# A change to a kernel

A Trainium2 kernel in raw Bass. Each change is traced through the code before it is run; then its result is given, and at the end why.

## The inputs

From the reference program:

~~~python
kernel_name = 'mk_flamingo_gated_d2_seqx_r8_46d71f'
~~~

The reference program's inputs, by name, type and shape:

~~~text
x: float32 [8, 100, 256]
ctx_512: float32 [8, 1444, 64]
g_xattn: float32 [2]
g_ffn: float32 [2]
L0_xattn_Wq: float32 [256, 256]
L0_xattn_Wkv_expand: float32 [512, 64]
L0_xattn_Wout: float32 [256, 256]
L0_ffn_router_w: float32 [8, 256]
L0_ffn_gate_up_proj: float32 [8, 256, 1024]
L0_ffn_down_proj: float32 [8, 512, 256]
L0_ffn_shared_gate_w: float32 [256, 512]
L0_ffn_shared_up_w: float32 [256, 512]
L0_ffn_shared_down_w: float32 [512, 256]
L1_xattn_Wq: float32 [2048, 256]
L1_xattn_w_kc_q: float32 [16, 128, 192]
L1_xattn_w_kc_kv: float32 [16, 128, 64]
L1_xattn_W_qr: float32 [16, 192, 64]
L1_xattn_W_kr: float32 [16, 64, 64]
L1_xattn_Wo: float32 [256, 2048]
L1_ffn_ln1_w: float32 [256]
L1_ffn_ln2_w: float32 [256]
L1_ffn_Wq: float32 [256, 4096]
L1_ffn_Wk: float32 [256, 512]
L1_ffn_Wv: float32 [256, 512]
L1_ffn_Wo: float32 [4096, 256]
L1_ffn_Wr: float32 [256, 32]
L1_ffn_expert_bias: float32 [32]
L1_ffn_Wg: float32 [32, 256, 128]
L1_ffn_Wu: float32 [32, 256, 128]
L1_ffn_Wd: float32 [32, 128, 256]
L1_ffn_Wsg: float32 [256, 128]
L1_ffn_Wsu: float32 [256, 128]
L1_ffn_Wsd: float32 [128, 256]
~~~

## The kernel

This version passes the check below. Parts that the changes do not touch are left out, as marked.

~~~python
import concourse.bass as bass
from concourse import mybir
from contextlib import ExitStack
fp32 = mybir.dt.float32
fp32r = mybir.dt.float32r
bf16 = mybir.dt.bfloat16
u32 = mybir.dt.uint32
ALU = mybir.AluOpType
ACT = mybir.ActivationFunctionType
AX = mybir.AxisListType
def flamingo(nc, a, out, scratch):
    P = 128
    B, S, D = a["ctx_T"].shape[0], a["rope_q"].shape[2], a["xT"].shape[0]
    T = B * S
    NC = D // P
    HALF = T // 2
    HB = B // 2
    SK, DC = a["ctx_T"].shape[2], a["ctx_T"].shape[1] // 2
    EPS = 1e-5
    MASKED = -1e30
    HPC = 8
    HD0 = P // HPC
    E0 = a["L0_ffn_gate_up_proj"].shape[0]
    I0 = a["L0_ffn_down_proj"].shape[1]
    SL0 = I0 // P
    H1 = a["L1_xattn_w_kc_qT"].shape[1]
    QB = a["L1_xattn_w_kc_qT"].shape[2]
    QH = QB // 2
    KT = 12
    KP = -(-SK // KT)
    KL = SK - (KT - 1) * KP
    HQ = H1 * S
# ... lines 33 to 39 stand in the diff
    E1 = a["L1_ffn_Wg"].shape[0]
    U0 = B * NC
    SCALE0 = float(HD0) ** -0.5
    SCALE1 = float(P) ** -0.5
    ctx = ExitStack()
    with ctx:
        def sb(name, shape, dt=fp32, stack=ctx):
            return stack.enter_context(nc.sbuf_tensor(name, shape, dt))
        def sem(name):
            return ctx.enter_context(nc.semaphore(name))
        xT = sb("xT", [P, NC, T])
        hT = sb("hT", [P, NC, T])
        xc = sb("xc", [P, NC, T])
        sq = sb("sq", [P, NC, T])
        rstd = sb("rstd", [P, T])
        ident = sb("ident", [P, P])
        identb = sb("identb", [P, P], bf16)
        mean_w = sb("mean_w", [P, P])
        causal = sb("causal", [S, S], bf16)
        hmask = sb("hmask", [P, HPC])
        gates = sb("gates", [P, 4])
# ... lines 61 to 68 left out
        PS = ctx.enter_context(nc.psum_tensor("PS", [P, 8, 512], fp32))
# ... lines 70 to 80 left out
        att0 = dict(D=sb("d0", [S, 3, HPC, S], stack=st), P=sb("p0", [S, 2, HPC, S], stack=st),
                    T=sb("pt0", [S, 2, HPC, S], stack=st), mx=sb("mx0", [S, 2, HPC], stack=st),
# ... lines 83 to 122 left out
        kcosN = sb("kcosN", [KP, KT, DC], stack=st)
        ksinN = sb("ksinN", [KP, KT, DC], stack=st)
        kvn = sb("kvn", [KP, 2, KT, DC], stack=st)
        kvs = rstd[0:KP, 0:KT * DC].rearrange("p (t d) -> p t d", d=DC)
# ... lines 127 to 129 left out
        wqrT = sb("wqrT", [DC, 2, HI, 2, QH], stack=st2)
        wkrT = sb("wkrT", [DC, 2, HI, 2, DC], stack=st2)
        wohT = sb("wohT", [P, 2, HI, D], stack=st2)
        kckv = sb("kckv", [P, 2, HI, DC], stack=st2)
        wp = sb("wp", [QH, H1, 2, P], stack=st2)
        ropeq = sb("ropeq", [QH, 4, S], stack=st2)
        qhk = sb("qhk", [P, 2, HALF], stack=st2)
        qlo = sb("qlo", [P, 2, HALF], fp32r, stack=st2)
        rp = sb("rp", [QH, 2, 4, HALF], stack=st2)
        rr = sb("rr", [QH, 2, 2, HALF], stack=st2)
        st2.close()
        st3 = ExitStack()
        kth = sb("kth", [P, 2, SK], fp32r, stack=st3)
        kl2 = sb("kl2", [DC + 2, 2, SK], fp32r, stack=st3)
        qm2 = sb("qm2", [DC + 2, 2, HQ], fp32r, stack=st3)
        prob = sb("prob", [KP, RING, 2, GC], stack=st3)
        ones = sb("ones", [KP, DC], stack=st3)
        keep = sb("keep", [DC + 2, 1], stack=st3)
        mx3 = sb("mx3", [P, MT, 3], stack=st3)
        nmx = sb("nmx", [P, MT], stack=st3)
        nmh = sb("nmh", [MT, P], fp32r, stack=st3)
# ... lines 151 to 157 stand in the diff
        st = ExitStack()
        h1 = sb("h1", [P, NC, T], stack=st)
        R = sb("R", [P, NC, T], stack=st)
        rope2 = sb("rope2", [P, 2, S], stack=st)
        st2 = ExitStack()
        kr = sb("kr", [P, G2, T], stack=st2)
        v2 = sb("v2", [S, B, G2 * P], stack=st2)
        wq2 = sb("wq2", [P, NC, HG * P], stack=st2)
        wo2 = sb("wo2", [P, HG, D], stack=st2)
        st3 = ExitStack()
        wk2 = sb("wk2", [P, NC, G2 * P], stack=st3)
        wv2 = sb("wv2", [P, NC, G2 * P], stack=st3)
        ksw = sb("ksw", [P, G2, T], stack=st3)
        tk = sb("tk", [P, G2, T], stack=st3)
        st3.close()
        st3 = ExitStack()
        q2 = sb("q2", [P, B, HG, S], stack=st3)
        qsw = sb("qsw", [P, 2, HALF], stack=st3)
        qt = sb("qt", [P, 2, HALF], stack=st3)
        vg = sb("vg", [S, B, P], stack=st3)
        o2 = sb("o2", [P, HG, B, S], stack=st3)
        att2 = dict(D=sb("d2", [S, 3, HG, S], stack=st3), P=sb("p2", [S, 2, HG, S], stack=st3),
                    T=sb("pt2", [S, 2, HG, S], stack=st3), mx=sb("mx2", [S, 2, HG], stack=st3),
# ... lines 181 to 194 left out
        stage = sem("stage")
        ld_x, ld_in, ld_small = sem("ld_x"), sem("ld_in"), sem("ld_small")
        made = sem("made")
        gate_s = sem("gate_s")
        NORMS = ("n0", "n1", "n2", "n3", "r0", "r1")
        ns = {k: sem(f"norm_{k}") for k in ("mean", "xc", "sq", "var", "sd", "rs")}
        p0 = {k: sem(f"l0_{k}") for k in ("q", "qe", "k", "v", "kx", "o", "vz")}
        ATT = ("s", "mx", "sub", "exp", "sum", "rec", "norm", "t", "pte", "pv", "pve")
        at = {k: sem(f"att_{k}") for k in ATT}
        RTR = ("lg", "lge", "top", "sig", "wt", "t", "te", "st", "x")
        ro0 = {k: sem(f"ro0_{k}") for k in RTR}
        ro2 = {k: sem(f"ro2_{k}") for k in RTR}
        def moe_sems(tag):
            s = {k: sem(f"{tag}_{k}") for k in ("gu", "sg", "act", "ah", "al", "d", "whi", "wlo", "hm", "hh", "hl")}
            s["ld"] = [sem(f"{tag}_ld{i}") for i in range(4)]
            s["sc"] = [sem(f"{tag}_sc{i}") for i in range(2)]
            return s
        ms0, ms1 = moe_sems("m0"), moe_sems("m1")
        ms1["aw"] = sem("m1_aw")
        ms0["aw"] = ms0["act"]
        xa = {k: sem(f"xa_{k}") for k in ("rope", "f", "fe", "fd", "qh", "qhe", "qb", "rp", "rr", "qp",
# ... lines 216 to 222 stand in the diff
        block = ctx.enter_context(nc.Block())
        ENG = 5
        def end_stage(eng, turn):
            eng.drain().then_inc(stage, 1)
            eng.wait_ge(stage, turn * ENG)
        ST_N0, ST_PROJ0, ST_ATT0, ST_OUT0, ST_N1, ST_RT0, ST_MOE0, ST_RES0, ST_N2 = range(1, 10)
        NA = H1 // HI
        ST_XA, ST_XB = ST_N2 + 1, ST_N2 + 2
        ST_N3 = ST_XB + 1
        ST_R0, ST_KV = ST_N3 + 1, ST_N3 + 2
        ST_F, ST_R1 = ST_KV + 1, ST_KV + 2
# ... lines 234 to 245 stand in the diff
        def half(h):
            return slice(h * HALF, (h + 1) * HALF)
        def toks(b):
            return slice(b * S, (b + 1) * S)
        @block.sync
        def _(sp):
            for c in range(NC):
                sp.dma_start(xT[:, c, :], a["xT"].rearrange("(c p) t -> c p t", p=P)[c]).then_inc(ld_x, 16)
            sp.dma_start(wq0T[:], a["L0_xattn_WqT"].rearrange("(c p) o -> p c o", p=P)).then_inc(ld_in, 16)
            sp.dma_start(c0T[:], a["ctx0T"]).then_inc(ld_in, 16)
            sp.dma_start(wkv0T[:], a["L0_xattn_WkvT"]).then_inc(ld_in, 16)
            sp.dma_start(wo0T[:], a["L0_xattn_WoutT"].rearrange("(c p) o -> p c o", p=P)).then_inc(ld_in, 16)
            sp.dma_start(rwT[:], a["L0_ffn_router_wT"].rearrange("(c p) o -> p c o", p=P)).then_inc(ld_in, 16)
            sp.dma_start(graw[:, 0:2], a["g_xattn"].rearrange("(o n) -> o n", o=1).to_broadcast([P, 2])).then_inc(ld_small, 16)
            sp.dma_start(graw[:, 2:4], a["g_ffn"].rearrange("(o n) -> o n", o=1).to_broadcast([P, 2])).then_inc(ld_small, 16)
            with nc.allow_non_contiguous_dma(reason="two weights a partition"):
                for n, w in enumerate(("L1_ffn_ln1_w", "L1_ffn_ln2_w")):
                    sp.dma_start(ln_w[:, n, :], a[w].rearrange("(c p) -> p c", p=P)).then_inc(ld_small, 16)
            sp.dma_start(wr[:], a["L1_ffn_Wr"].rearrange("(c p) e -> p c e", p=P)).then_inc(ld_small, 16)
            sp.dma_start(ebias[:], a["L1_ffn_expert_bias"].rearrange("(o n) -> o n", o=1).to_broadcast([S, E1])).then_inc(ld_small, 16)
            for t in range(ST_N0, ST_N1):
# ... lines 267 to 271 left out
            def load_slice(m, ms, v, slot, first, gate, up, down, weighted=False, halves=False):
# ... lines 273 to 277 left out
                ld = ms["ld"][slot]
                sp.dma_start(m["wf"][:, slot, 0:2, :], gate).then_inc(ld, 16)
                sp.dma_start(m["wf"][:, slot, 2:4, :], up).then_inc(ld, 16)
                if halves:
                    sp.dma_start(m["wf"][:, slot, 4, :], down[:, 0, :]).then_inc(ld, 16)
                    sp.dma_start(m["wf"][:, slot, 5, :], down[:, 1, :]).then_inc(ld, 16)
                else:
                    sp.dma_start(m["wf"][:, slot, 4:6, :], down).then_inc(ld, 16)
            gu0 = a["L0_ffn_gate_up_proj"].rearrange("e (c p) n -> e p c n", p=P)
            dn0 = a["L0_ffn_down_proj"].rearrange("e (j p) (m n) -> e j p m n", p=P, n=P)
            def load0(it, first):
                for j in range(2 * SL0):
                    ex = it * 2 + j // SL0
                    k = j % SL0
                    if k == 0:
                        load_scale(ex, j // SL0, first)
                    if not (first and j < 4):
                        load_slice0(ex, it * 2 * SL0 + j, j, False)
            def load_scale(ex, slot, first):
                if not first:
                    sp.wait_ge(ms0["hm"], ex - 1)
                sp.dma_start(m0["sc"][:, slot, :], scratch[bass.ds(ex, 1), :].to_broadcast([P, T])).then_inc(ms0["sc"][slot], 16)
            def load_slice0(ex, v, j, first):
                k = j % SL0
                load_slice(m0, ms0, v, j % 4, first,
                           gu0[ex, :, :, k * P:(k + 1) * P], gu0[ex, :, :, I0 + k * P:I0 + (k + 1) * P], dn0[ex, k])
# ... lines 304 to 336 left out
                sp.dma_start(krt[:], a["ctx_T"][b]).then_inc(xb["ldt"], 16)
                sp.dma_start(ksw1[:], a["ctx_Tswap"][b]).then_inc(xb["ldt"], 16)
            def load_values(b):
                sp.dma_start(kvn[:, b % 2], a["ctx_N"][b]).then_inc(xb["ldn"], 16)
                sp.dma_start(kvs, a["ctx_Nswap"][b]).then_inc(xb["ldn"], 16)
            for tab, src in ((kcosT, "rope_kcosT"), (ksinT, "rope_ksinT"), (kcosN, "rope_kcosN"), (ksinN, "rope_ksinN")):
                sp.dma_start(tab[:], a[src]).then_inc(xb["tab"], 16)
            load_turned(0)
            load_values(0)
            for t in range(2, NA):
                sp.wait_ge(xa["f"], (t - 1) * HI)
                load_folds(t)
            for t in range(2, NA):
                sp.wait_ge(xa["qb"], (t - 1) * (2 * HI))
                load_queries(t)
            end_stage(sp, ST_XA)
            for b in range(-1, B):
                if b + 2 < B:
                    sp.wait_ge(xb["kl"], 3 * (b + 2))
                    load_turned(b + 2)
# ... lines 357 to 363 stand in the diff
                    for r, src in ((DC, nmh), (DC + 1, nml)):
                        row = qm2.bitcast(fp32)[r:r + 1, (b + 1) % 2, :]
                        body, tail = src.bitcast(fp32)[0:MT - 1, :], src.bitcast(fp32)[MT - 1:MT, MT * P - HQ:P]
                        sp.dma_start(row[:, 0:(MT - 1) * P].rearrange("o (m n) -> o m n", n=P), body).then_inc(xb["qm"], 16)
                        sp.dma_start(row[:, (MT - 1) * P:HQ], tail).then_inc(xb["qm"], 16)
            end_stage(sp, ST_XB)
            sp.dma_start(wk2[:], a["L1_ffn_Wk"].rearrange("(c p) n -> p c n", p=P)).then_inc(fs["ldk"], 16)
            sp.dma_start(wv2[:], a["L1_ffn_Wv"].rearrange("(c p) n -> p c n", p=P)).then_inc(fs["ldk"], 16)
            for n in range(2):
                sp.dma_start(rope2[:, n, :], a["rope_f"][n]).then_inc(fs["tab"], 16)
            wq2_d = a["L1_ffn_Wq"].rearrange("(c p) n -> p c n", p=P)
            wo2_d = a["L1_ffn_Wo"].rearrange("(g h p) n -> g p h n", p=P, h=HG)
            def load_wq2(t):
                sp.dma_start(wq2[:], wq2_d[:, :, bass.ds(t * (HG * P), HG * P)]).then_inc(fs["ldq"], 16)
            def load_wo2(t):
                sp.dma_start(wo2[:], wo2_d[t]).then_inc(fs["ldo"], 16)
            load_wq2(0)
            load_wo2(0)
            for t in range(ST_N3, ST_KV + 1):
                end_stage(sp, t)
# ... lines 384 to 419 left out
        def _(pool):
# ... lines 421 to 429 left out
            pool.affine_select(out=ident[:], in_=ident[:], compare_op=ALU.not_equal, fill=1.0, base=0,
                               pattern=[[-1, P]], channel_multiplier=1).then_inc(made, 1)
            pool.affine_select(out=causal[:], in_=causal[:], compare_op=ALU.is_ge, fill=MASKED, base=0,
                               pattern=[[-1, S]], channel_multiplier=1).then_inc(made, 1)
            pool.affine_select(out=hmask[:], in_=hmask[:], compare_op=ALU.is_ge, fill=0.0, base=0,
                               pattern=[[-HD0, HPC]], channel_multiplier=1).then_inc(made, 1)
            pool.wait_ge(made, 10)
            pool.affine_select(out=hmask[:], in_=hmask[:], compare_op=ALU.is_ge, fill=0.0, base=HD0 - 1,
# ... lines 438 to 453 left out
            def expand_values(u):
                b, c = u // NC, u % NC
                if u >= 4:
                    pool.wait_ge(at["pv"], u - 3)
# ... lines 458 to 473 left out
            def low_weights(m, ms, v, slot, first):
# ... lines 475 to 477 left out
                pool.tensor_tensor(m["wl"][:, slot], m["wf"][:, slot], m["wh"][:, slot].bitcast(fp32),
                                   ALU.subtract).then_inc(ms["wlo"], 1)
            def scaled_low(ex, slot, first):
                pool.wait_ge(ms0["hh"], ex + 1)
                if not first:
                    pool.wait_ge(ms0["gu"], (ex - 1) * (2 * SL0))
                pool.tensor_tensor(moe0["hl"][:, slot], moe0["hs"][:], moe0["hh"][:, slot].bitcast(fp32),
# ... lines 485 to 500 left out
            def rotate_turned(b, n):
                g, k = n // 3, n % 3
                cols = slice(SEG[g][0], SEG[g][0] + SEG[g][1])
# ... lines 504 to 539 left out
            pool.affine_select(out=keep[:], in_=keep[:], compare_op=ALU.is_ge, fill=0.0, base=DC - 1,
                               pattern=[[0, 1]], channel_multiplier=-1).then_inc(xb["z"], 1)
            pool.wait_ge(xb["z"], 3)
            def add_probabilities(b, s):
                n, t, i = b * SP_ + s, s % KT, b * 2 + s // KT
                if t == 0 or ADDS[t] is None:
                    return
                pool.wait_ge(xb["ex"], n + 1)
                if t == 1:
                    if i >= 1:
                        pool.wait_ge(xb["ad"], 3 * i)
                    pool.tensor_tensor(accp, prob[:, (n - 1) % RING], prob[:, n % RING], ALU.add).then_inc(xb["ap"], 1)
                else:
                    pool.wait_ge(xb["ap"], 8 * i + ADDS[t] - 1)
                    pool.tensor_tensor(accp, accp, prob[:, n % RING], ALU.add).then_inc(xb["ap"], 1)
            for n in range(9):
                rotate_turned(1, n)
            for b in range(B):
                turns = iter(range(9))
                for s in range(SP_):
# ... lines 560 to 563 left out
                    if b + 2 < B:
                        for _ in range({12: 2, 15: 2, 17: 1, 19: 2, 21: 1, 23: 1}.get(s, 0)):
                            rotate_turned(b + 2, next(turns))
# ... lines 567 to 595 left out
        def _(act):
            act.wait_ge(ld_small, 96)
            act.activation(gates[:], graw[:], ACT.Tanh).then_inc(gate_s, 1)
            def norm(t, src):
                s, n = ns, 2 * NORMS.index(t)
                for h in range(2):
# ... lines 602 to 606 left out
                    act.activation(sq[:, :, half(h)], inp[:, :, half(h)], ACT.Square).then_inc(s["sq"], 1)
# ... lines 608 to 612 left out
            for c in range(NC):
                for h in range(2):
                    act.wait_ge(p0["q"], c * 2 + h + 1)
                    act.activation(q0T[:, c, half(h)], PS[:, c * 2 + h, 0:HALF], ACT.Copy).then_inc(p0["qe"], 1)
            for b in range(0, B, 2):
                act.wait_ge(p0["v"], b // 2 + 1)
                act.activation(v0[:, b:b + 2, :], PS[0:S, b // 2, :].rearrange("p (b n) -> p b n", b=2),
                               ACT.Copy)
# ... lines 621 to 624 left out
            def keep_transposed(m, n0, u):
                act.wait_ge(at["t"], n0 + u + 1)
                if u >= 2:
                    act.wait_ge(at["pv"], n0 + u - 1)
                act.activation(m["T"][:, u % 2].rearrange("p (k h) s -> p k (h s)", k=2), PS[0:S, 4:6, 0:4 * S],
                               ACT.Copy).then_inc(at["pte"], 1)
            def keep0(u):
                act.wait_ge(at["pv"], u + 1)
                act.activation(o0T[:, u % NC, toks(u // NC)], PS[:, 6 + u % 2, 0:S], ACT.Copy).then_inc(at["pve"], 1)
# ... lines 634 to 644 left out
            def high_weights(m, ms, v, slot, turn, first, each):
                act.wait_ge(ms["ld"][slot], turn * each)
                if not first:
                    act.wait_ge(ms["d"], 2 * v - 6)
                act.activation(m["wh"][:, slot], m["wf"][:, slot], ACT.Copy).then_inc(ms["whi"], 1)
# ... lines 650 to 652 left out
            for h in range(2):
                act.wait_ge(ro0["t"], h + 1)
                act.activation(rT0[:, half(h)], PS[0:E0, 2 + h, 0:HALF], ACT.Copy).then_inc(ro0["te"], 1)
# ... lines 656 to 661 left out
            def high_act(m, ms, n, k, first, ready="aw"):
# ... lines 663 to 665 left out
                act.activation(m["ah"][:, k % 4], m["act"][:, k % 4], ACT.Copy).then_inc(ms["ah"], 1)
# ... lines 667 to 677 left out
            def scaled_high(ex, slot, first):
                act.wait_ge(ms0["hm"], ex + 1)
                if not first:
                    act.wait_ge(ms0["gu"], (ex - 1) * (2 * SL0))
                act.activation(moe0["hh"][:, slot], moe0["hs"][:], ACT.Copy).then_inc(ms0["hh"], 1)
# ... lines 683 to 698 left out
            for h in range(H1):
                act.wait_ge(xa["f"], h + 1)
                act.activation(wp[:, h].rearrange("p c n -> p (c n)"), PS[0:QH, 4 + 2 * (h % 2), 0:2 * P], ACT.Copy).then_inc(xa["fe"], 1)
            for s in range(2 * H1 + 3):
                if s < 2 * H1:
# ... lines 704 to 706 left out
                    act.activation(qhk[:, s % 2], PS[:, s % 2, 0:HALF], ACT.Copy).then_inc(xa["qhe"], 1)
                u = s - 3
                if u >= 0:
                    act.wait_ge(xa["qp"], u + 1)
                    dst = qs[:, (u % 2) * HB:(u % 2) * HB + HB, u // 2, :]
                    act.activation(dst[0:DC], PS[0:DC, 6 + u % 2, 0:HALF].rearrange("p (b s) -> p b s", s=S), ACT.Copy).then_inc(xa["qhi"], 1)
                    if u >= 2:
                        act.wait_ge(xa["qst"], u - 1)
                    act.activation(qlo[DC:P, u % 2], PS[DC:P, 6 + u % 2, 0:HALF], ACT.Copy).then_inc(xa["qlo"], 1)
            end_stage(act, ST_XA)
            def high_keys(b, g):
                cols = slice(SEG[g][0], SEG[g][0] + SEG[g][1])
                act.wait_ge(xb["rot"], 9 * b + 3 * g + 3)
                if b >= 2:
                    act.wait_ge(xb["s"], SP_ * (b - 1))
                act.activation(kth[:, b % 2, cols], krt[:, cols], ACT.Copy).then_inc(xb["kth"], 1)
            def high_queries(b):
                if b >= 2:
                    act.wait_ge(xb["s"], SP_ * (b - 1))
                if b == 0:
                    act.wait_ge(xb["z"], 3)
                act.activation(qm2[:, b % 2], qs[0:DC + 2, b].rearrange("p h s -> p (h s)"), ACT.Copy,
                               scale=keep[:, 0:1]).then_inc(xb["q2"], 1)
            def probabilities(b, s):
                n, k = b * SP_ + s, key_rows(s % KT)
                act.wait_ge(xb["s"], n + 1)
# ... lines 733 to 768 stand in the diff
            norm("r0", hT)
            end_stage(act, ST_R0)
            H = P // 2
            for n in range(2 * G2):
                act.wait_ge(fs["k"], n + 1)
                for lo, hi in ((slice(0, H), slice(H, P)), (slice(H, P), slice(0, H))):
                    act.activation(ksw[lo, n // 2, half(n % 2)], PS[hi, n, 0:HALF], ACT.Copy).then_inc(fs["kw"], 1)
            for b in range(B):
                act.wait_ge(fs["v"], b + 1)
                act.activation(v2[:, b, :], PS[0:S, b, :], ACT.Copy)
            end_stage(act, ST_KV)
            def swap_queries(it, n):
                act.wait_ge(fs["q"], it * (2 * HG) + n + 1)
                if n >= 2:
                    act.wait_ge(fs["qs"], it * (2 * HG) + n - 1)
                act.activation(qsw[0:H, n % 2], PS[H:P, QBANK[n], 0:HALF], ACT.Copy).then_inc(fs["qw"], 1)
                act.activation(qsw[H:P, n % 2], PS[0:H, QBANK[n], 0:HALF], ACT.Copy).then_inc(fs["qw"], 1)
            with act.Fori(0, G2) as it:
                n0 = it * B + U0
                act.activation(vg[:], v2[:, :, bass.ds(it * P, P)], ACT.Copy).then_inc(fs["vg"], 1)
                for n in range(2 * HG - 4):
                    swap_queries(it, n)
                for s in range(B + 3):
# ... lines 792 to 798 left out
                    if s >= 3:
                        u = s - 3
                        act.wait_ge(at["pv"], n0 + u + 1)
                        act.activation(o2[:, :, u, :].rearrange("p (k h) s -> p k h s", k=2),
                                       PS[:, 6:8, 0:4 * S].rearrange("p k (h s) -> p k h s", h=4), ACT.Copy).then_inc(at["pve"], 1)
# ... lines 804 to 806 left out
            act.activation(moe1["hh"][:, 0], h1[:], ACT.Copy).then_inc(ms1["hh"], 1)
            act.wait_ge(ms1["ld"][0], 48)
            act.activation(moe1["wh"][:, 0], moe1["wf"][:, 0], ACT.Copy).then_inc(ms1["whi"], 1)
            act.wait_ge(ro2["lg"], 1)
            act.activation(sc2[:], PS[0:S, 0, 0:B * E1].rearrange("p (b e) -> p b e", e=E1), ACT.Sigmoid).then_inc(ro2["sig"], 1)
            for h in range(2):
                act.wait_ge(ro2["t"], h + 1)
                act.activation(rT2[:, half(h)], PS[0:E1, 2 + h, 0:HALF], ACT.Copy).then_inc(ro2["te"], 1)
# ... lines 815 to 826 left out
        def _(dve):
            def norm(t, src, dst, w=None):
# ... lines 829 to 835 left out
                for h in range(2):
                    dve.wait_ge(s["sd"], n + h + 1)
                    dve.reciprocal(sq[:, 0, half(h)], rstd[:, half(h)]).then_inc(s["rs"], 1)
                    dve.wait_ge(s["rs"], n + h + 1)
                    if w is None:
                        dve.tensor_tensor(dst[:, :, half(h)], inp[:, :, half(h)],
                                          sq[:, 0:1, half(h)].to_broadcast([P, NC, HALF]), ALU.mult)
                    else:
                        for c in range(NC):
                            dve.scalar_tensor_tensor(dst[:, c, half(h)], inp[:, c, half(h)], ln_w[:, w, c:c + 1],
                                                     sq[:, 0, half(h)], ALU.mult, ALU.mult)
# ... lines 847 to 864 left out
            def inverse_sum(m, n0, u):
# ... lines 866 to 868 left out
                dve.reciprocal(m["sm"][:, u % 3], m["mx"][:, u % 2]).then_inc(at["rec"], 1)
# ... lines 870 to 907 left out
            def product(m, ms, n, k, first, slot=None, q=None):
# ... lines 909 to 911 left out
                if slot is None:
                    dve.tensor_tensor(m["act"][:, k % 4], m["sg"][:, k % 2], PS[:, 2 * (k % 2) + 1, 0:HALF], ALU.mult).then_inc(ms["act"], 1)
                else:
                    dve.tensor_tensor(m["aw"][:, k % 2], m["sg"][:, k % 2], PS[:, 2 * (k % 2) + 1, 0:HALF], ALU.mult).then_inc(ms["act"], 1)
                    dve.wait_ge(ms["act"], n + 1)
                    dve.tensor_tensor(m["act"][:, k % 4], m["aw"][:, k % 2], m["wb"][:, slot, half(q)], ALU.mult).then_inc(ms["aw"], 1)
# ... lines 918 to 929 left out
            def scale_tokens(ex, slot, first, turn):
                dve.wait_ge(ms0["sc"][slot], turn * 16)
                if not first:
                    dve.wait_ge(ms0["hl"], ex)
                dve.tensor_tensor(moe0["hs"][:], hT[:], moe0["sc"][:, slot:slot + 1, :].to_broadcast([P, NC, T]),
# ... lines 935 to 963 left out
                dve.tensor_copy(w2p[half_, 4 * (h // 8) + h % 4, :], PS[half_, 5 + 2 * (h % 2), 0:D]).then_inc(xa["fd"], 1)
            dve.wait_ge(xa["rope"], 64)
            for u in range(2 * H1 + 2):
                if u < 2 * H1:
                    dve.wait_ge(xa["qb"], u + 1)
                    if u >= 2:
                        dve.wait_ge(xa["rr"], 2 * u - 2)
                    bl = 2 + 2 * (u % 2)
                    lo = PS[0:QH, bl, 0:HALF].rearrange("p (b s) -> p b s", s=S)
                    hi = PS[0:QH, bl + 1, 0:HALF].rearrange("p (b s) -> p b s", s=S)
                    o = [rp[:, u % 2, n].rearrange("p (b s) -> p b s", s=S) for n in range(4)]
                    dve.tensor_tensor(o[0], lo, cosl, ALU.mult).then_inc(xa["rp"], 1)
                    dve.tensor_tensor(o[1], hi, sinl, ALU.mult).then_inc(xa["rp"], 1)
                    dve.tensor_tensor(o[2], hi, cosh, ALU.mult).then_inc(xa["rp"], 1)
                    dve.tensor_tensor(o[3], lo, sinh, ALU.mult).then_inc(xa["rp"], 1)
                w = u - 2
                if w >= 0:
                    dve.wait_ge(xa["qlo"], w + 1)
                    dst = qs[:, (w % 2) * HB:(w % 2) * HB + HB, w // 2, :]
                    dve.tensor_tensor(dst[DC:P], PS[DC:P, 6 + w % 2, 0:HALF].rearrange("p (b s) -> p b s", s=S),
# ... lines 984 to 990 stand in the diff
                dve.tensor_tensor(kl2[0:DC, b % 2, cols], krt[0:DC, cols], kth[0:DC, b % 2, cols].bitcast(fp32),
                                  ALU.subtract).then_inc(xb["kl"], 1)
            def maximum(u):
# ... lines 994 to 1002 stand in the diff
                dve.wait_ge(xb["fill"], k + 1)
                if b >= 1:
                    dve.wait_ge(xb["qm"], 64 * b)
# ... lines 1006 to 1011 stand in the diff
                    dve.wait_ge(xb["ex"], n + 1)
                    dve.tensor_tensor(accd, prob[:, (n - 4) % RING], prob[:, n % RING], ALU.add).then_inc(xb["ad"], 1)
                elif s == 0:
                    n = i * KT + KT - 1
                    dve.wait_ge(xb["ex"], n + 1)
                    dve.wait_ge(xb["ad"], 3 * i + 1)
                    dve.tensor_tensor(accd[0:KL], accd[0:KL], prob[0:KL, n % RING], ALU.add).then_inc(xb["ad"], 1)
                else:
# ... lines 1020 to 1030 stand in the diff
            def latent_residual(b):
                k = next(slot)
                dve.wait_ge(xb["fill"], k + 1)
                for c in range(NC):
# ... lines 1035 to 1040 stand in the diff
            for u in range(NU):
                k = maximum(u)
# ... lines 1043 to 1052 stand in the diff
                    if s in (0, 1) and b >= 1:
                        add_probabilities(2 * b - 1, s)
                    if s in (KT, KT + 1):
# ... lines 1056 to 1066 stand in the diff
                        maxima_rows(b + 1)
            end_stage(dve, ST_XB)
            norm("n3", xT, hT)
            end_stage(dve, ST_N3)
            norm("r0", hT, h1, 0)
            dve.tensor_copy(R[:], hT[:])
            end_stage(dve, ST_R0)
            dve.wait_ge(fs["tab"], 32)
            cq, sn = (rope2[:, n, None, :].to_broadcast([P, HB, S]) for n in range(2))
            for n in range(2 * G2):
                k_, w_, t_ = (t[:, n // 2, half(n % 2)].rearrange("p (b s) -> p b s", s=S) for t in (kr, ksw, tk))
                dve.wait_ge(fs["kw"], 2 * n + 2)
                dve.tensor_tensor(t_, PS[:, n, 0:HALF].rearrange("p (b s) -> p b s", s=S), cq, ALU.mult).then_inc(fs["kc"], 1)
                dve.tensor_tensor(w_, w_, sn, ALU.mult).then_inc(fs["m"], 1)
                dve.wait_ge(fs["kc"], n + 1)
                dve.wait_ge(fs["m"], n + 1)
                dve.tensor_tensor(k_, t_, w_, ALU.add)
            end_stage(dve, ST_KV)
            def rotate_queries(it, n):
                dve.wait_ge(fs["qw"], it * (4 * HG) + 2 * n + 2)
                v = slice((n // HG) * HB, (n // HG + 1) * HB)
# ... lines 1088 to 1131 left out
            dve.reciprocal(wi2[:], ws2[:]).then_inc(ro["x"], 1)
# ... lines 1133 to 1151 left out
        def _(pe):
# ... lines 1153 to 1155 left out
            def norm(t, src):
# ... lines 1157 to 1162 left out
                for h in range(2):
                    pe.wait_ge(s["sq"], n + h + 1)
                    for c in range(NC):
                        last = mm(PS[:, 2 + h, 0:HALF], mean_w[:], sq[:, c, half(h)], start=(c == 0), stop=(c == NC - 1))
# ... lines 1167 to 1193 left out
            def scores0(u):
# ... lines 1195 to 1198 left out
                for k in range(2):
                    bank = PS[0:S, 2 * (u % 2) + k, 0:4 * S]
                    mm(bank.rearrange("p (h s) -> p h s", s=S), identb[0:S, 0:S], causal[:, None, :].to_broadcast([S, 4, S]), start=True, stop=False)
                    last = mm(bank, q0T[:, c, toks(b)], kx[:, u % 4, 4 * k:4 * k + 4, :].rearrange("p h s -> p (h s)"),
                              start=False, stop=True)
                last.then_inc(at["s"], 1)
            def values0(u):
# ... lines 1206 to 1212 left out
                last.then_inc(at["pv"], 1)
# ... lines 1214 to 1304 left out
            for s in range(2 * H1 + 2):
# ... lines 1306 to 1314 left out
                u = s - 1
                if 0 <= u < 2 * H1:
                    pe.wait_ge(xa["qhe"], u + 1)
                    if u >= 2:
                        pe.wait_ge(xa["rp"], 4 * u - 4)
                    elif u == 0:
                        pe.wait_ge(xa["fe"], H1)
                        pe.wait_ge(xa["fd"], H1)
                    h = u // 2
                    for c in range(2):
                        last = mm(PS[0:QH, 2 + 2 * (u % 2) + c, 0:HALF], kcq[:, (h // HI) % 2, h % HI, c * QH:(c + 1) * QH], qhk[:, u % 2],
                                  start=True, stop=True)
                    last.then_inc(xa["qb"], 1)
                u = s - 2
                if u >= 0:
                    pe.wait_ge(xa["rr"], 2 * u + 2)
                    if u >= 2:
                        pe.wait_ge(xa["qst"], u - 1)
                        pe.wait_ge(xa["qhi"], u - 1)
                    for c in range(2):
# ... lines 1335 to 1346 stand in the diff
                if m == 0:
                    pe.wait_ge(xb["kth"], 3 * b + g + 1)
                    pe.wait_ge(xb["kl"], 3 * b + g + 1)
# ... lines 1350 to 1360 stand in the diff
                n, hp, t = b * SP_ + s, s // KT, s % KT
                keys = slice(t * KP, t * KP + key_rows(t))
                if s == 0:
                    pe.wait_ge(xb["qm"], 64 * (b + 1))
                if n >= 2:
                    pe.wait_ge(xb["ex"], n - 1)
                for g in range(2):
                    mm(PS[0:key_rows(t), 2 * (n % 2) + g, 0:GC], kth[:, b % 2, keys],
                       qs[:, b, 8 * hp + 4 * g:8 * hp + 4 * g + 4].rearrange("p h s -> p (h s)"), start=True, stop=False)
                for g in range(2):
                    last = mm(PS[0:key_rows(t), 2 * (n % 2) + g, 0:GC], kl2[:, b % 2, keys],
# ... lines 1372 to 1397 stand in the diff
                        last = mm(PS[:, k, c * S:(c + 1) * S], w2p[:, p, c * P:(c + 1) * P], cx[:, p], start=(p == 0), stop=(p == H1 // 2 - 1))
                last.then_inc(xb["fill"], 1)
            for u in range(NU):
# ... lines 1401 to 1420 stand in the diff
            end_stage(pe, ST_XB)
            norm("n3", xT)
            end_stage(pe, ST_N3)
            norm("r0", None)
            end_stage(pe, ST_R0)
            pe.wait_ge(fs["ldk"], 32)
            for n in range(2 * G2):
                g, q = n // 2, n % 2
                for c in range(NC):
                    last = mm(PS[:, n, 0:HALF], wk2[:, c, g * P:(g + 1) * P], h1[:, c, half(q)], start=(c == 0), stop=(c == NC - 1))
                last.then_inc(fs["k"], 1)
            for b in range(B):
                pe.wait_ge(fs["kc"], b + 1)
                for c in range(NC):
                    last = mm(PS[0:S, b, :], h1[:, c, toks(b)], wv2[:, c, :], start=(c == 0), stop=(c == NC - 1))
                last.then_inc(fs["v"], 1)
            end_stage(pe, ST_KV)
            with pe.Fori(0, G2) as it:
                pe.wait_ge(fs["ldq"], it * 16 + 16)
                def queries2(n):
# ... lines 1441 to 1461 left out
                def values2(u):
# ... lines 1463 to 1471 left out
                    last_.then_inc(at["pv"], 1)
# ... lines 1473 to 1513 left out
def kernel(**inputs):
# ... lines 1515 to 1517 left out
    def rope(length, dim, theta=10000.0):
        inv = np.float32(1.0) / np.float32(theta) ** (np.arange(0, dim, 2, dtype=np.float32) / np.float32(dim))
        ang = np.arange(length, dtype=np.float32)[:, None] * inv[None, :]
        return np.sin(ang).astype(np.float32), np.cos(ang).astype(np.float32)
    B, S, D = inputs["x"].shape
    SK, DC = inputs["ctx_512"].shape[1:]
    KT = 12
    KP = -(-SK // KT)
# ... lines 1526 to 1533 left out
    def tiled(t):
        pad = np.zeros(t.shape[:-2] + (KT * KP - SK, DC), np.float32)
        t = np.concatenate([t, pad], axis=-2)
        return np.swapaxes(t.reshape(t.shape[:-2] + (KT, KP, DC)), -3, -2)
# ... lines 1538 to 1572 left out
~~~

## The check

Each version is built for the chip and then run in the instruction-level simulator with its race detector on. The run must end, and the outputs must be finite and agree with the reference within bounds. A version can fail by a data race, a semaphore race, a deadlock, NaN or inf, wrong values, a read of memory that it has not written, or a refusal by the build. The simulator fills memory that was never written with NaN and refuses most reads of bytes that still belong to an earlier tile.

## Change 1, to the kernel above

~~~diff
--- before.py
+++ after.py
@@ -33,7 +33,7 @@
     MT = -(-HQ // P)
     SEG = [(0, 482), (482, 482), (964, SK - 964)]
     GC = 4 * S
-    RING = 6
+    RING = 12
     NH2 = a["L1_ffn_Wq"].shape[1] // P
     G2 = a["L1_ffn_Wk"].shape[1] // P
     HG = NH2 // G2
@@ -151,7 +151,7 @@
         nml = sb("nml", [MT, P], fp32r, stack=st3)
         accp = xc[0:KP, 0].rearrange("p (g n) -> p g n", g=2)
         accd = xc[0:KP, 1].rearrange("p (g n) -> p g n", g=2)
-        craw, crec = sq[:, 0, 0:GC], sq[:, 0, GC:2 * GC]
+        craw, crec, csum = sq[:, 0, 0:GC], sq[:, 0, GC:2 * GC], sq[:, 1, 0:GC]
         cx = hT[:, 0].rearrange("p (j s) -> p j s", s=S)
         st3.close()
         st.close()
@@ -216,7 +216,7 @@
                                           "qlo", "qhi", "qst")}
         xl = {k: [sem(f"xa_{k}{i}") for i in range(2)] for k in ("ldf", "ldq")}
         xb = {k: sem(f"xb_{k}") for k in ("tab", "ldt", "ldn", "rot", "nrot", "z", "one", "kth", "kl", "q2", "fill", "free",
-                                          "nmx", "nmh", "qm", "s", "ex", "ap", "ad", "pv", "raw", "cx")}
+                                          "nmx", "nmh", "qm", "s", "ex", "ap", "ad", "pv", "raw", "sums", "inv", "cx")}
         fs = {k: sem(f"f_{k}") for k in ("ldk", "tab", "k", "kw", "kc", "v", "m",
                                          "ldq", "ldo", "vg", "q", "qw", "qc", "qs", "qa", "o", "oa")}
         fin, done, stored = sem("fin"), sem("done"), sem("stored")
@@ -234,12 +234,17 @@
         ST_RT1, ST_MOE1, ST_STORE = ST_R1 + 1, ST_R1 + 2, ST_R1 + 3
         SP_ = 2 * KT
         NU = 3 * MT
-        UNITS = (0, 0, 0, 2, 3, 5, 8, 10, 11, 14, 16, 18, 21, 23, 25, 28, 29, 32, 34, 37, 39, 39, 39, 39, 39)
+        UNITS = (0, 0, 0, 0, 2, 4, 6, 8, 11, 14, 16, 18, 21, 24, 26, 29, 30, 32, 34, 36, 39, 39, 39, 39, 39)
         ADDS = (1, 1, 2, None, 3, 4, 5, None, 6, 7, 8, None)
         def key_rows(t):
             return KP if t < KT - 1 else KL
         def slots_before_rows(b):
-            return NU + 1 + (0 if b == 0 else NU + 2 + (b - 1) * (NU + 4))
+            return NU + 1 + (0 if b == 0 else NU + 1 + (b - 1) * (NU + 2))
+        def slot_sums(i):
+            p, late = (i + 1) // 2, i % 2 == 0
+            first = NU + 1 + (0 if p == 0 else NU + 2 + (p - 1) * (NU + 4) - (0 if p < B else NU + 1))
+            units = UNITS[KT + 4 if late else 4] if p + 1 < B else 0
+            return first + units + (2 if late and p >= 1 else 0)
         def unit_columns(m):
             return slice(m * P, m * P + P) if m < MT - 1 else slice(HQ - P, HQ)
         QBANK = (0, 2, 4, 5, 6, 7, 1, 3, 4, 5, 6, 7, 6, 7, 6, 7)
@@ -357,7 +362,7 @@
                 if 0 <= b < B - 1:
                     sp.wait_ge(xb["nrot"], 3 * (b + 1))
                     if b > 0:
-                        sp.wait_ge(xb["pv"], 8 * b)
+                        sp.wait_ge(xb["pv"], 4 * b)
                     load_values(b + 1)
                 if b + 1 < B:
                     sp.wait_ge(xb["free"], slots_before_rows(b + 1))
@@ -733,36 +738,44 @@
                 if n >= RING:
                     m = n - RING
                     i, t = m // KT, m % KT
-                    act.wait_ge(xb["pv"], m // 3 + 1)
+                    act.wait_ge(xb["pv"], m // 6 + 1)
                     if ADDS[t] is None:
                         act.wait_ge(xb["ad"], 3 * i + (2 if t == KT - 1 else 1))
                     else:
                         act.wait_ge(xb["ap"], 8 * i + ADDS[t])
                 act.activation(prob[0:k, n % RING], PS[0:k, 2 * (n % 2):2 * (n % 2) + 2, 0:GC], ACT.Exp).then_inc(xb["ex"], 1)
             def keep_context(i):
-                act.wait_ge(xb["pv"], 4 * i + 4)
+                act.wait_ge(xb["pv"], 2 * i + 2)
                 if i >= 1:
                     act.wait_ge(xb["cx"], i)
                 act.activation(craw, PS[:, 7, 0:GC], ACT.Copy).then_inc(xb["raw"], 1)
+            def keep_sums(i, k):
+                act.wait_ge(xb["fill"], k + 1)
+                if i >= 1:
+                    act.wait_ge(xb["inv"], 4 * i)
+                act.activation(csum, PS[:, 4 + k % 3, 0:GC], ACT.Copy).then_inc(xb["sums"], 1)
             high_keys(0, 0)
             high_queries(0)
             high_keys(0, 1)
             high_keys(0, 2)
             for b in range(B + 1):
-                for s in range(SP_ if b < B else 4):
+                for s in range(SP_ if b < B else 5):
                     more = b + 1 < B
-                    if s == 0 and more:
-                        high_keys(b + 1, 0)
                     if s == 3 and b >= 1:
                         keep_context(2 * b - 1)
                     if s == KT + 3:
                         keep_context(2 * b)
+                    if s == 4 and b >= 1:
+                        keep_sums(2 * b - 1, slot_sums(2 * b - 1))
+                    if s == KT + 4:
+                        keep_sums(2 * b, slot_sums(2 * b))
                     if b < B:
                         probabilities(b, s)
-                    if s == 1 and more:
+                    if s == 2 and more:
+                        high_keys(b + 1, 0)
                         high_queries(b + 1)
-                    if s in (2, 4) and more:
-                        high_keys(b + 1, s // 2)
+                        high_keys(b + 1, 1)
+                        high_keys(b + 1, 2)
             end_stage(act, ST_XB)
             norm("n3", None)
             end_stage(act, ST_N3)
@@ -984,7 +997,7 @@
                                       qlo[DC:P, w % 2].bitcast(fp32).rearrange("p (b s) -> p b s", s=S),
                                       ALU.subtract).then_inc(xa["qst"], 1)
             end_stage(dve, ST_XA)
-            slot = iter(range(1 << 20))
+            slot, freed = iter(range(1 << 20)), iter(range(1, 1 << 20))
             def low_keys(b, g):
                 cols = slice(SEG[g][0], SEG[g][0] + SEG[g][1])
                 dve.wait_ge(xb["kth"], 3 * b + g + 1)
@@ -994,9 +1007,9 @@
                 k, g, m = next(slot), u // MT, u % MT
                 dve.wait_ge(xb["fill"], k + 1)
                 dve.tensor_reduce(mx3[:, m, g:g + 1], PS[:, 4 + k % 3, 0:SEG[g][1]], AX.X, ALU.max).then_inc(xb["free"], 1)
-                return k
+                return next(freed)
             def negative_maxima(b, k):
-                dve.wait_ge(xb["free"], k + 1)
+                dve.wait_ge(xb["free"], k)
                 dve.tensor_reduce(nmx[:], mx3[:], AX.X, ALU.max, negate=True).then_inc(xb["nmx"], 1)
             def maxima_rows(b):
                 k = next(slot)
@@ -1006,6 +1019,7 @@
                 dve.tensor_copy(nmh[:], PS[0:MT, 4 + k % 3, 0:P]).then_inc(xb["nmh"], 1)
                 dve.wait_ge(xb["nmh"], b + 1)
                 dve.tensor_tensor(nml[:], PS[0:MT, 4 + k % 3, 0:P], nmh[:].bitcast(fp32), ALU.subtract).then_inc(xb["free"], 1)
+                next(freed)
             def add_probabilities(i, s):
                 if s == 8:
                     n = i * KT + 7
@@ -1020,11 +1034,11 @@
                     dve.wait_ge(xb["ap"], 8 * i + 8)
                     dve.wait_ge(xb["ad"], 3 * i + 2)
                     dve.tensor_tensor(accd, accd, accp, ALU.add).then_inc(xb["ad"], 1)
+            def inverse_sums(i, j):
+                dve.wait_ge(xb["sums"], i + 1)
+                dve.reciprocal(crec[:, j * S:(j + 1) * S], csum[:, j * S:(j + 1) * S]).then_inc(xb["inv"], 1)
             def normalise_context(i):
-                k = next(slot)
-                dve.wait_ge(xb["fill"], k + 1)
-                dve.reciprocal(crec, PS[:, 4 + k % 3, 0:GC]).then_inc(xb["free"], 1)
-                dve.wait_ge(xb["free"], k + 1)
+                dve.wait_ge(xb["inv"], 4 * i + 4)
                 dve.wait_ge(xb["raw"], i + 1)
                 dve.tensor_tensor(cx[:, 4 * (i % 2):4 * (i % 2) + 4], craw.rearrange("p (j s) -> p j s", s=S),
                                   crec.rearrange("p (j s) -> p j s", s=S), ALU.mult).then_inc(xb["cx"], 1)
@@ -1035,6 +1049,7 @@
                     dst = xT[:, c, toks(b)]
                     last = dve.scalar_tensor_tensor(dst, PS[:, 4 + k % 3, c * S:(c + 1) * S], gates[:, 1:2], dst, ALU.mult, ALU.add)
                 last.then_inc(xb["free"], 1)
+                next(freed)
             dve.memset(kl2[DC:DC + 2].bitcast(fp32), 1.0).then_inc(xb["one"], 1)
             for g in range(3):
                 low_keys(0, g)
@@ -1043,10 +1058,11 @@
             negative_maxima(0, k)
             maxima_rows(0)
             for b in range(B + 1):
-                for s in range(SP_ if b < B else 8):
+                for s in range(SP_ if b < B else 11):
                     more = b + 1 < B
-                    if s in (0, 3, 5) and more:
-                        low_keys(b + 1, s // 2)
+                    if s == 2 and more:
+                        for g in range(3):
+                            low_keys(b + 1, g)
                     if more:
                         for u in range(UNITS[s], UNITS[s + 1]):
                             k = maximum(u)
@@ -1056,11 +1072,17 @@
                         add_probabilities(2 * b, s - KT)
                     if s in (8, KT + 8):
                         add_probabilities(2 * b + s // KT, 8)
-                    if s == 3 and b >= 1:
+                    if s == 3 and b >= 1 or s == KT + 3:
+                        next(slot)
+                    if 4 <= s < 8 and b >= 1:
+                        inverse_sums(2 * b - 1, s - 4)
+                    if s == 7 and b >= 1:
                         normalise_context(2 * b - 1)
-                    if s == KT + 3:
+                    if KT + 4 <= s < KT + 8:
+                        inverse_sums(2 * b, s - KT - 4)
+                    if s == KT + 7:
                         normalise_context(2 * b)
-                    if s == 7 and b >= 1:
+                    if s == 10 and b >= 1:
                         latent_residual(b - 1)
                     if s == 20 and more:
                         negative_maxima(b + 1, k)
@@ -1335,12 +1357,14 @@
                         last = mm(PS[:, 6 + u % 2, 0:HALF], wp[:, u // 2, c, :], rr[:, u % 2, c], start=(c == 0), stop=(c == 1))
                     last.then_inc(xa["qp"], 1)
             end_stage(pe, ST_XA)
-            slot = iter(range(1 << 20))
-            def next_slot():
-                k = next(slot)
+            held = []
+            def next_slot(emptied_by):
+                k = len(held)
                 if k >= 3:
-                    pe.wait_ge(xb["free"], k - 2)
+                    pe.wait_ge(*held[k - 3])
+                held.append(emptied_by)
                 return 4 + k % 3
+            freed = iter(range(1, 1 << 20))
             def queries_keys(b, u):
                 g, m = u // MT, u % MT
                 cols, keys = unit_columns(m), slice(SEG[g][0], SEG[g][0] + SEG[g][1])
@@ -1350,11 +1374,11 @@
                 if u == 0:
                     pe.wait_ge(xb["one"], 1)
                     pe.wait_ge(xb["q2"], b + 1)
-                bank = PS[:, next_slot(), 0:SEG[g][1]]
+                bank = PS[:, next_slot((xb["free"], next(freed))), 0:SEG[g][1]]
                 mm(bank, qs[:, b].rearrange("p h s -> p (h s)")[:, cols], kth[:, b % 2, keys], start=True, stop=False)
                 mm(bank, qm2[:, b % 2, cols], kl2[:, b % 2, keys], start=False, stop=True).then_inc(xb["fill"], 1)
             def maxima_turned(b):
-                k = next_slot()
+                k = next_slot((xb["free"], next(freed)))
                 pe.wait_ge(xb["nmx"], b + 1)
                 pe.transpose(PS[0:MT, k, 0:P], nmx[:], ident[:]).then_inc(xb["fill"], 1)
             def scores(b, s):
@@ -1372,26 +1396,26 @@
                               qm2[:, b % 2, (2 * hp + g) * GC:(2 * hp + g + 1) * GC], start=False, stop=True)
                 last.then_inc(xb["s"], 1)
             def values(c):
-                b, i = c // 8, c // 4
-                if c % 8 == 0:
+                b, i = c // 4, c // 2
+                if c % 4 == 0:
                     pe.wait_ge(xb["nrot"], 3 * (b + 1))
-                if c % 4 == 0 and i >= 1:
+                if c % 2 == 0 and i >= 1:
                     pe.wait_ge(xb["raw"], i)
-                pe.wait_ge(xb["ex"], 3 * c + 3)
-                for n in range(3 * c, 3 * c + 3):
+                pe.wait_ge(xb["ex"], 6 * c + 6)
+                for n in range(6 * c, 6 * c + 6):
                     t = n % KT
                     for g in range(2):
                         last = mm(PS[g * DC:g * DC + DC, 7, 0:GC], kvn[0:key_rows(t), b % 2, t], prob[0:key_rows(t), n % RING, g],
                                   start=(t == 0), stop=(t == KT - 1))
                 last.then_inc(xb["pv"], 1)
             def probability_sums(i):
-                k = next_slot()
+                k = next_slot((xb["sums"], i + 1))
                 pe.wait_ge(xb["ad"], 3 * i + 3)
                 for g in range(2):
                     last = mm(PS[g * DC:g * DC + DC, k, 0:GC], ones[:], accd[:, g], start=True, stop=True)
                 last.then_inc(xb["fill"], 1)
             def project(b):
-                k = next_slot()
+                k = next_slot((xb["free"], next(freed)))
                 pe.wait_ge(xb["cx"], 2 * b + 2)
                 for c in range(NC):
                     for p in range(H1 // 2):
@@ -1401,20 +1425,20 @@
                 queries_keys(0, u)
             maxima_turned(0)
             for b in range(B + 1):
-                for s in range(SP_ if b < B else 8):
+                for s in range(SP_ if b < B else 11):
                     n, more = b * SP_ + s, b + 1 < B
                     if b < B:
                         scores(b, s)
                     if more:
                         for u in range(UNITS[s], UNITS[s + 1]):
                             queries_keys(b + 1, u)
-                    if s % 3 == 2 and 5 <= n < B * SP_ + 3:
-                        values((n - 5) // 3)
+                    if s % 6 == 2 and 8 <= n < B * SP_ + 3:
+                        values((n - 8) // 6)
                     if s == 3 and b >= 1:
                         probability_sums(2 * b - 1)
                     if s == KT + 3:
                         probability_sums(2 * b)
-                    if s == 7 and b >= 1:
+                    if s == 10 and b >= 1:
                         project(b - 1)
                     if s == 20 and more:
                         maxima_turned(b + 1)
~~~

### Trace

1. The diff, in order.
 - `RING` goes from 6 to 12, so `prob` doubles.
 - `csum = sq[:, 1, 0:GC]` is new, as are semaphores `sums` and `inv`.
 - `UNITS` is rescheduled, `slots_before_rows` now counts only `free` increments, and `slot_sums` is new.
 - Sync: the `pv` threshold becomes `4 * b`.
 - ACT: `pv` waits use m // 6 and 2i + 2; `keep_sums` is added; key and query copies move to s == 2; the tail is 5 steps.
 - DVE: a `freed` counter is added, `low_keys` moves to s == 2, reciprocals are split in four, the normalise steps are 7 and 19, the residual step is 10.
 - PE: `held` list for banks 4 to 6, `values` over six tiles, project at s == 10.

2. Shapes. `UNITS` ends in 39 = 3·MT, so MT = 13. `8 * hp + 4 * g` gives H1 = 16. The view of `xc[0:KP, 0]` as (g n) with n = GC gives T = 8S, so B = 8. Gate weights fill `wf[:, slot, 0:2, :]`, so NC = 2. Hence `sq[:, 1]` exists. S lies between 97 and 104; with S = 100, GC is 400 and a bank holds it.

3. Space. `prob` grows by 6·800·4 = 19,200 bytes, to 38,400. Other large residents: four token arrays 25,600, `kth` and `kl2` about 11.5 KB each, `qm2` 12,800, `kvn` 6,144. Shapes of `qs`, `w2p`, `krt`, `kcosT` and `ksinT` are left out. A guess at them comes to about 201,000 bytes, under the roughly 208 KiB usable, but with only about 12 KB for other unseen tensors. The total cannot be formed; this stays an open risk.

4. Do PE and DVE number slots alike? PE per b: units, sums at s = 3 (b ≥ 1), project at 10, sums at 15, turned at 20. DVE: `maximum` over the same ranges, `next(slot)` at 3 (b ≥ 1) or KT + 3, residual at 10, rows at 20. Within s = 3 and s = 10 both place units first. They match, including b = 8, where only 3 and 10 fire.

5. `freed`. PE takes a number for units, turned and project. DVE increments `free` in `maximum`, `maxima_rows` and `latent_residual` in the same order. `negative_maxima` waits `free >= k` with k the 1-based number of the last unit, correct also after the residual at 10. For Sync: rows 0 give 39 + 1 = 40; rows 1 give 40 + 39 + 1 = 80; rows 2 add 39 + 1 + 1 = 41. The formula gives 40, 80, 121.

6. `slot_sums`. Batch 0 uses 41 slots (39, sums, turned), so batch 1 starts at 81 = NU+1+NU+2. A middle batch uses 43. Batch 7 uses 3 (sums, project, sums), matching the subtraction of NU + 1 when p = 8. i = 0: 40 + UNITS[16] = 70, and PE has issued 30 units by s = 15, so slot 70 is right. i = 1: 81 + UNITS[4] = 83, right. i = 2: 81 + 30 + 2 = 113: two earlier non-unit slots, right. Every slot raises `fill` once, so `fill >= k + 1` names its slot.

7. Can a bank be rewritten before ACT copies the sums? `held` stores `(xb["sums"], i + 1)`, and slot k + 3 waits for it. ACT raises it on completion of the `csum` copy. DVE no longer reads the sums from that bank, and its reads of other slots in that bank are ordered against ACT's copy by the `held` waits and `fill`, so no unordered pair is left.

8. `csum`, `crec`, `craw`. `keep_sums` waits `inv >= 4 * i`, all four reciprocals of the prior i. The reciprocals wait `sums >= i + 1`. Could a reciprocal overwrite `crec` under the earlier multiply? ACT's `keep_context(i)` waits `cx >= i` before `keep_sums(i)` on the same queue, so `sums` is raised only after that multiply completed. `normalise_context` waits `inv >= 4i + 4`, closing the same-engine read-after-write. All 128 rows of `csum` come from g = 0 and 1.

9. `accd`. The old `fill` wait on DVE is gone; does DVE at s = 8 overwrite `accd` while PE reads it for the sums? DVE at s = 4 waits `sums`, which follows ACT's `fill` wait, which follows that matmul. Likewise i = 2b at steps 15 and 16 precedes the next batch's s = 8. Ordered.

10. `values`. n = 8 gives c = 0, n = 14 gives c = 1, n = 194 gives c = 31, the last of 32. Each batch has four and each i two, so `4 * b`, `2 * i + 2` and `m // 6 + 1` agree. `pv` for c = 4b−1 comes at s = 2, and `keep_context(2b-1)` at s = 3 waits 4b. Bank 7 restarts at c = 4b after `raw >= 2b`.

11. Ring. n = 12 reuses slot 0: `pv >= 1` and `ap >= 1`; PE issues c = 0 at step 8, before it needs `ex` 13. In general c for n is issued by step n − 4, so no cycle. t = 3 and 7 wait `ad` 3i+1, t = 11 waits 3i+2, each naming the DVE reader; other t wait for the Pool add that reads them.

12. s = 2 and s = 3 as a deadlock question. ACT does `probabilities(b,2)`, needing scores 2 and the ring waits of step 11, then all key segments, waiting `rot` up to 9(b+1)+9. Pool finishes these in batch b−1 (2+2+1+2+1+1 = 9 turns), or ahead of the loop for b = 0. DVE's `low_keys` need only `kth`. PE's first units, at s = 3, wait `q2`, `kth`, `kl`. `probability_sums` then waits `ad` from DVE s = 1. Slot k − 3 there is the earlier turned slot, already freed. Unit 4 at s = 5 waits `sums` from ACT s = 4, which needs PE s = 3 and DVE work of batch b−1. No cycle. Sync sees `kl` earlier than before.

13. Overwrite of `kth` and `qm2` of batch b−1: `high_keys(b+1)` and `high_queries(b+1)` wait `s >= 24 * b`. `kl2` is written after `kth`, thus after the same scores. Sync writes the `qm2` rows after `free` of rows b+1, behind the unit matmuls and `q2`.

14. `cx`. Project(b−1) waits `cx >= 2b`, raised at DVE s = 7. The next write, at s = 19, follows the residual's `fill` wait at s = 10. In the tail ACT covers steps 3 and 4, DVE 4 to 7 and 10, PE 2, 3 and 10: all served.

15. Pool lines around `rotate_turned` and value rotation are left out; whether one names `pv` or `sq[:, 1]` cannot be seen, and nothing printed suggests it.

16. Weighing: every counter printed agrees with its new schedule. The riskiest access is ACT's read of the sums bank by a computed slot number, closed by `fill >= k + 1` with the formula checked at i = 0, 1, 2 and p = 8, plus the `sums` entry in `held`. Remaining doubt is SBUF space for the larger `prob`. The forecast is a pass.

Verdict before the run: it passes the check (chance of passing: 83 in 100).

### Result

The version deadlocked.

~~~text
DeadlockException: Deadlock detected!
simulate(): machine quiescent with 40 timeline(s) still parked — deadlock:
  core 0 I-11038: parked on SemWait { wait: SyncWait { sync_type: semaphore, id: 100, ant_name: Some("stage"), wait_mode: sem_ge_imm, wait_value: Some(55), wait_reg: None }, receive_overhead_ns: 29 }
  core 0 I-1591: parked on SemWait { wait: SyncWait { sync_type: semaphore, id: 100, ant_name: Some("stage"), wait_mode: sem_ge_imm, wait_value: Some(55), wait_reg: None }, receive_overhead_ns: 8 }
  core 0 I-3557: parked on SemWait { wait: SyncWait { sync_type: semaphore, id: 100, ant_name: Some("stage"), wait_mode: sem_ge_imm, wait_value: Some(55), wait_reg: None }, receive_overhead_ns: 4 }
  core 0 I-449: parked on SemWait { wait: SyncWait { sync_type: semaphore, id: 100, ant_name: Some("stage"), wait_mode: sem_ge_imm, wait_value: Some(55), wait_reg: None }, receive_overhead_ns: 0 }
[cut]
~~~

## Trying a fix

The four printed lines are waits for `stage` at 55, which is 5 times `ST_XB` = 11; the rest is cut. Four engines have thus likely ended this stage and one has not. The change lengthens the DVE tail from `range(8)` to 11 steps, so that the residual can run at `s == 10`. In batch B = 8 step 8 now also meets `if s in (8, KT + 8):`, which has no batch guard, and calls `add_probabilities(16, 8)`. There n = 16·12 + 7 = 199 and DVE waits for `ex` at 200, but ACT raises `ex` only 8·24 = 192 times. The repair must keep this add to real batches. A guard there keeps the residual's step and PE's matching `project`; the other calls reached in the tail serve existing halves.

~~~diff
--- before.py
+++ after.py
@@ -1071,5 +1071,5 @@
                     if s in (KT, KT + 1):
                         add_probabilities(2 * b, s - KT)
-                    if s in (8, KT + 8):
+                    if s in (8, KT + 8) and b < B:
                         add_probabilities(2 * b + s // KT, 8)
                     if s == 3 and b >= 1 or s == KT + 3:
~~~

With the guard, DVE in batch 8 goes from the multiply at step 7 to `latent_residual(7)` at step 10, whose `fill` PE raises after `cx` reaches 16, and then adds its `stage` count. The real batches keep their adds, and no counter or allocation changes. The run already got through the earlier batches without a reported race. The remaining risk is a race or a wrong value in the last residual or a later stage, which seems small. Chance of passing: 93 in 100.

The patched version passed the check.

The pass confirms that the unguarded step 8 at b = 8 was the fault and that no second one lay behind it within this check; the patched version was not run on a chip. The guard cures it: it drops only a call for a half that does not exist. It adds no wait and gives up nothing of the change. The printed code shows no other place to mend.

## Why change 1 failed

A wait for at least a count ends only if the increments already made and those that can still arrive together reach that count; by the code, `ex` stops at 192 and the wait asks for 200. Before the change `range(8)` ended the DVE tail at step 7, so the loop bound stood in for the missing guard. The Trainium skill's page on debugging hangs lists unsatisfiable semaphore waits as a usual cause, so a chip would be expected to hang too (not run).

The trace in hindsight. The forecast of a pass was wrong. Step 14 is where it failed: "In the tail ACT covers steps 3 and 4, DVE 4 to 7 and 10, PE 2, 3 and 10: all served." The list omits DVE's steps 0, 1 and 8. Putting s = 8 into each condition of the DVE body at b = 8 would have shown the unguarded call. Step 10 already had 32 value groups of six tiles, hence 192 `ex` increments to hold against its wait.

Step 4's "only 3 and 10 fire" holds for slots alone and says nothing of other calls. Step 16's "every counter printed agrees with its new schedule" is false for the same reason. Step 1 names the 5-step tail of ACT but leaves out that the DVE and PE tails grow from 8 to 11 steps.

Step 9 also names a wrong successor. After the sums for i = 2b at s = 15, the next overwrite of `accd` is at s = KT + 8 = 20 of the same batch, not at the next batch's s = 8. The ordering still holds, because DVE's `sums` wait at s = 16 precedes it.

The space risk of step 3 did not come true: the patched version, with the same `prob`, was built and passed.

To carry over. When a change lengthens the drain iterations of a software pipeline, evaluate every condition in the loop body at each newly reached step, and compare each wait it issues with the total number of increments.
